# A change to a kernel

A Trainium2 kernel in raw Bass. Each change is traced through the code before it is run; then its result is given, and at the end why.

## The inputs

The reference program's inputs, by name, type and shape:

~~~text
L0_attn_x: float32 [2, 2048, 128]
L0_attn_time_decay: float32 [128]
L0_attn_time_first: float32 [128]
L0_attn_time_shift: float32 [1, 1, 128]
L0_attn_Wk: float32 [128, 128]
L0_attn_Wv: float32 [128, 128]
L0_attn_Wr: float32 [128, 128]
L0_attn_Wck: float32 [512, 128]
L0_attn_Wcv: float32 [128, 512]
L0_attn_Wcr: float32 [128, 128]
L0_attn_ln1_w: float32 [128]
L0_attn_ln1_b: float32 [128]
L0_attn_ln2_w: float32 [128]
L0_attn_ln2_b: float32 [128]
L0_ffn_w1_w: float32 [512, 128]
L0_ffn_w1_s: float32 [512]
L0_ffn_w2_w: float32 [512, 128]
L0_ffn_w2_s: float32 [512]
L0_ffn_h1_w: float32 [512, 512]
L0_ffn_h1_s: float32 [512]
L0_ffn_h2_w: float32 [512, 512]
L0_ffn_h2_s: float32 [512]
L0_ffn_w3_w: float32 [128, 512]
L0_ffn_w3_s: float32 [128]
L1_attn_W_in: float32 [128, 512]
L1_attn_conv_w: float32 [4, 1, 256]
L1_attn_conv_b: float32 [256]
L1_attn_W_x: float32 [256, 96]
L1_attn_W_dt: float32 [64, 256]
L1_attn_b_dt: float32 [256]
L1_attn_A_log: float32 [256, 16]
L1_attn_D: float32 [256]
L1_attn_W_out: float32 [256, 128]
L1_ffn_gate_w: float32 [128, 8]
L1_ffn_gate_b: float32 [8]
L1_ffn_w1: float32 [8, 128, 512]
L1_ffn_w3: float32 [8, 128, 512]
L1_ffn_w2: float32 [8, 512, 128]
~~~

## The kernel

This version passes the check below. Parts that the changes do not touch are left out, as marked.

~~~python
from contextlib import ExitStack, contextmanager
import concourse.bass as bass
from concourse import mybir
F32 = mybir.dt.float32
BF16 = mybir.dt.bfloat16
F16 = mybir.dt.float16
ALU = mybir.AluOpType
ACT = mybir.ActivationFunctionType
AX = mybir.AxisListType
P = 128
B = 2
T = 2048
# ... lines 13 to 15 left out
FC = FFN // P
# ... lines 17 to 21 left out
E = 8
EPS = 1e-5
WS = 64.0
# ... lines 25 to 44 left out
        def sb(name, shape, dt=F32, scope=ctx):
            return scope.enter_context(nc.sbuf_tensor(name, shape, dt))
# ... lines 47 to 117 left out
def finish(nc, ctx, src, outT):
    done = ctx.enter_context(nc.semaphore("out_done"))
# ... lines 120 to 132 left out
def phase_time_mix(nc, G):
    vec, X, XA, G2, col, ds = G.vec, G.X, G.XA, G.G2, G.col, G.ds
    mem = ExitStack()
    with mem:
        def sb(name, shape, dt=F32):
            return mem.enter_context(nc.sbuf_tensor(name, shape, dt))
# ... lines 139 to 162 left out
        S = mem.enter_context(semaphores_of_phase(nc, "tm_", names))
# ... lines 164 to 167 left out
        def _(sp):
            sp.dma_start(X[:, 0, 0:N], G.xT[:, 0, 0:N]).then_inc(S["x_row0"], 16)
            sp.dma_start(X[:, 1, 0:N], G.xT[:, 1, 0:N]).then_inc(S["x_row1"], 16)
            sp.wait_ge(S["x_row1"], 16)
            sp.dma_start(X[:, :, N:2 * N], G.xT[:, :, N:2 * N]).then_inc(G.x_loaded, 16)
            with sp.Fori(2, NT) as t:
                sp.wait_ge(G.x_loaded, t * 16 - 16)
                sp.dma_start(X[:, :, ds(t)], G.xT[:, :, ds(t)]).then_inc(G.x_loaded, 16)
            for dst, src in ((G.cvw[:, :, :], G.cv_w), (G.ternw[:, :, :], G.tern_w), (G.hidw[:, :, :, :], G.hid_w),
                             (G.w3w[:, :], G.w3_w)):
                sp.dma_start(dst, src).then_inc(G.ffn_loaded, 16)
            for dst, src in ((G.ssmw[:, :], G.ssm_w), (G.dtw[:, :], G.dt_w), (G.sel[:, :, :], G.selectors)):
                sp.dma_start(dst, src).then_inc(G.ssm_loaded, 16)
# ... lines 181 to 275 left out
        def _(act):
# ... lines 277 to 287 left out
            def inverse_roots(t):
                for b in range(B):
# ... lines 290 to 292 left out
                    nc.scalar.activation(lnv[:, b, N:2 * N], bank[:], ACT.Ln, bias=G.eps2_c,
                                         scale=1.0 + EPS).then_inc(S["logs"], 1)
# ... lines 295 to 299 left out
                    nc.scalar.activation(rstd[:, b, :], lnv[:, b, :], ACT.Exp, scale=-0.5).then_inc(S["rstd"], 1)
# ... lines 301 to 304 left out
            def ln2_inverse_root(t):
                for b in range(B):
# ... lines 307 to 312 left out
                    nc.scalar.activation(rstd[:, b, 0:N], lnv[:, b, 0:N], ACT.Exp, scale=-0.5).then_inc(S["rstd2"], 1)
# ... lines 314 to 368 left out
        def _(dve):
# ... lines 370 to 431 left out
            def sums(t):
                for b in range(B):
# ... lines 434 to 436 left out
                    nc.vector.tensor_tensor_scan(run[:, b, 2, 1:N + 1], fac[:, b, 0, :], fac[:, b, 1, :],
                                                 run[:, b, 2, 0:1], ALU.mult, ALU.add).then_inc(S["sums"], 1)
# ... lines 439 to 454 left out
            def numerators(t):
                for b in range(B):
                    dve.wait_ge(S["bv"], at(t, b))
                    nc.vector.tensor_tensor_scan(run[:, b, 3, 1:N + 1], fac[:, b, 0, :], bv[:, b, :],
                                                 run[:, b, 3, 0:1], ALU.mult, ALU.add).then_inc(S["numer"], 1)
            def blend(t):
# ... lines 461 to 469 left out
                for b in range(B):
                    dve.wait_ge(S["blend"], at(t, b))
                    nc.vector.tensor_tensor(o[:, b, :], o[:, b, :], run[:, b, 3, 0:N], ALU.add).then_inc(S["shift"], 1)
# ... lines 473 to 505 left out
def phase_ffn(nc, G):
# ... lines 507 to 510 left out
    with mem:
        def sb(name, shape, dt=F32):
            return mem.enter_context(nc.sbuf_tensor(name, shape, dt))
        scaled = sb("scaled2", [P, B, N])
# ... lines 515 to 544 left out
        Y = [mem.enter_context(nc.psum_tensor(f"pY2_{b}", [P, N], F32)) for b in range(B)]
# ... lines 546 to 557 left out
        S = mem.enter_context(semaphores_of_phase(nc, "ffn_", names))
# ... lines 559 to 563 left out
        GROUPS = 2 * B * FC
# ... lines 565 to 577 left out
        def _(pe):
# ... lines 579 to 635 left out
            def head_after(t, g, first):
                for b, f in KEYS_AFTER.get(g, ()):
                    if (b, f) == (0, 0):
                        pe.wait_ge(S["hidden"], nth(t - 1, B - 1, FC - 1))
# ... lines 640 to 645 left out
                if g in (2, 3):
                    if not first:
                        pe.wait_ge(S["scaledC"], at(t - 2, g - 2))
# ... lines 649 to 667 left out
            def body(t, first, last_):
                pe.wait_ge(S["w_low"], TERN)
                for b in range(B):
                    pe.wait_ge(S["z_low"], at(t, b))
                    for f in range(FC):
                        i = b * FC + f
                        if i >= 2:
                            pe.wait_ge(S["hidden"], t * (B * FC) + (i - 1))
# ... lines 676 to 682 left out
                        last.then_inc(S["up"], 1)
# ... lines 684 to 687 left out
                for g in range(GROUPS):
                    layer, b, o = group(g)
                    hi, lo, ready, up = ((A_hi, A_lo, S["hidden_low"], S["up1"]), (B_hi, B_lo, S["gelu1_low"], S["up2"]))[layer]
# ... lines 691 to 694 left out
                    elif BANK[g] < 3:
                        pe.wait_ge(S["hidden"], nth(t, B - 1, FC - 2 + BANK[g] // 2))
# ... lines 697 to 704 left out
                    last.then_inc(up, 1)
                    if not last_:
                        head_after(t + 1, g, first)
                for b in range(B):
                    if not last_:
                        pe.wait_ge(S["normedB"], at(t + 1, b))
                    elif not first:
                        pe.wait_ge(S["scaledC"], at(t - 1, b))
# ... lines 713 to 716 left out
                    last.then_inc(S["down"], 1)
# ... lines 718 to 724 left out
            for c in range(CB):
                pe.wait_ge(S["diag"], c + 1)
                nc.tensor.matmul(R[1 + c][:], G.ones, stage[:, c, :], start=True, stop=True).then_inc(S["spread"], 1)
# ... lines 728 to 743 left out
        def _(act):
            def square(b, src, done, ready, count, scale=1.0):
                act.wait_ge(ready, count)
                nc.scalar.activation(sq[:, b, :], src[:], ACT.Square, scale=scale).then_inc(done, 1)
            def inverse_root(b, src, variance, log, done, count):
# ... lines 749 to 751 left out
                nc.scalar.activation(rstd[:, b, :], lnv[:, b, :], ACT.Exp, scale=-0.5).then_inc(done, 1)
            def weights_high(i):
                w, hi, _ = weights[i]
                nc.scalar.activation(hi, w, ACT.Copy, scale=WS).then_inc(S["w_high"], 1)
            def key_relu(t, b, f, bank):
# ... lines 757 to 760 left out
                nc.scalar.activation(relu[:, i % 2, :], bank[:], ACT.Relu, scale=KS / (WS * WS)).then_inc(S["relus"], 1)
            def gate(t, b):
                act.wait_ge(S["gate_in"], at(t, b))
                nc.scalar.activation(rc[:, b, :], M[b][:], ACT.Tanh, scale=0.5 / WS).then_inc(S["gate"], 1)
# ... lines 765 to 776 left out
            def head():
# ... lines 778 to 780 left out
                nc.scalar.activation(w3_hi[:, :], Y[0][:], ACT.Copy, scale=WS).then_inc(S["w3_high"], 1)
# ... lines 782 to 826 left out
            def body(t, first, last_):
# ... lines 828 to 830 left out
                for b in range(B):
                    for f in range(FC):
                        i = b * FC + f
                        act.wait_ge(S["up"], nth(t, b, f))
                        if i >= 2:
                            act.wait_ge(S["hidden"], t * (B * FC) + (i - 1))
                        nc.scalar.activation(silu[:, i % 2, :], R[2 * (i % 2)][:], ACT.Silu,
                                             scale=col("w1_s", f)).then_inc(S["silus"], 1)
# ... lines 839 to 843 left out
                for g in range(GROUPS):
                    layer, b, o = group(g)
                    scales, up, done, low_before, low = (
                        ("h1_s", S["up1"], S["gelu1"], S["hidden_low"], S["gelu1_low"]),
                        ("h2_s", S["up2"], S["gelu2"], S["gelu1_low"], S["gelu2_low"]))[layer]
                    act.wait_ge(up, nth(t, b, o))
                    act.wait_ge(low if b else low_before, nth(t, b - 1 if b else B - 1, o))
                    nc.scalar.activation(stage[:, o, :], R[BANK[g]][:], ACT.Gelu, scale=col(scales, o)).then_inc(done, 1)
# ... lines 852 to 866 left out
            nc.scalar.activation(mix[:, 0, :], mix[:, 0, :], ACT.Exp, scale=-0.5).then_inc(G.ssm["rstd"], 1)
# ... lines 868 to 911 left out
        def _(dve):
# ... lines 913 to 917 left out
            def scale(b, src, ready, done, count, dst, factor=1.0):
# ... lines 919 to 921 left out
            def add_residual(t, b, scaled_, added):
                dve.wait_ge(scaled_, at(t, b))
                nc.vector.tensor_tensor(X[:, b, ds(t)], X[:, b, ds(t)], scaled[:, b, :], ALU.add).then_inc(added, 1)
            def mixing(t, rows_):
                if not isinstance(t, int) or t:
                    dve.wait_ge(S["keys"], nth(t - 1, B - 1, FC - 1))
                for b in rows_:
                    nc.vector.tensor_scalar(tsg[:, b, :], G2[:, b, ds(t)], col("time_shift"), col("ln2_b"),
                                            ALU.mult, ALU.add).then_inc(S["tsg"], 1)
                for b in rows_:
                    dve.wait_ge(S["tsg"], at(t, b))
                    nc.vector.scalar_tensor_tensor(out=mix[:, b, :], in0=G2[:, b, ds(t, 1)], scalar=G.one_m_ts,
                                                   in1=tsg[:, b, :], op0=ALU.mult, op1=ALU.add).then_inc(S["mixed"], 1)
# ... lines 935 to 952 left out
            def gated(t, b):
                dve.wait_ge(S["values"], at(t, b))
                dve.wait_ge(S["gate"], at(t, b))
                nc.vector.scalar_tensor_tensor(out=rc[:, b, :], in0=rc[:, b, :], scalar=1.0, in1=Y[b][:],
                                               op0=ALU.add, op1=ALU.mult).then_inc(S["gated"], 1)
            def residual(t, b):
                dve.wait_ge(S["gated"], at(t, b))
                nc.vector.scalar_tensor_tensor(out=z[:, b, :], in0=rc[:, b, :], scalar=0.5 / (WS * KS),
                                               in1=XA[:, b, ds(t)], op0=ALU.mult, op1=ALU.add).then_inc(S["residual"], 1)
# ... lines 962 to 1030 left out
            def body(t, first, last_):
                if not first and not last_:
                    mixing(t + 1, range(B))
                for i in range(B * FC + 1):
                    if i < B * FC:
                        b, f = i // FC, i % FC
                        dve.wait_ge(S["silus"], nth(t, b, f))
# ... lines 1038 to 1041 left out
                        nc.vector.scalar_tensor_tensor(out=stage[:, f, :], in0=R[2 * (i % 2) + 1][:],
                                                       scalar=col("w2_s", f), in1=silu[:, i % 2, :],
                                                       op0=ALU.mult, op1=ALU.mult).then_inc(S["hidden"], 1)
                    if i:
                        b, f = (i - 1) // FC, (i - 1) % FC
                        dve.wait_ge(S["hidden"], nth(t, b, f))
# ... lines 1048 to 1083 left out
            for c in range(CB):
                dve.wait_ge(S["spread"], c + 1)
# ... lines 1086 to 1117 left out
def phase_ssm(nc, G):
# ... lines 1119 to 1123 left out
    with mem:
        def sb(name, shape, dt=F32):
            return mem.enter_context(nc.sbuf_tensor(name, shape, dt))
# ... lines 1127 to 1134 left out
        scaled = sb("scaled3", [P, B, N])
# ... lines 1136 to 1151 left out
        S = G.ssm
# ... lines 1153 to 1176 left out
        def _(sp):
            sp.dma_start(G.gatew[:, :], G.gate_w).then_inc(G.gate_loaded, 16)
            w2 = G.moe_w2.rearrange("p (e u) m -> p e (u m)", e=E // 2)
            for i in range(PIECES):
                if i >= 2:
                    sp.wait_ge(S["w_low"], i - 1)
# ... lines 1183 to 1185 left out
        def _(pe):
            def prep(t, b, step):
                if step == 0:
                    wait_past(pe, S["relu"], chunk(t, b, 0) - 1)
                    wait_past(pe, S["scaledC"], at(t, b) - 3)
# ... lines 1191 to 1224 left out
            def next_stage(n):
                i, step = divmod(n, 2)
                if step == 0:
                    pe.wait_ge(S["addedC"], i + 1)
                    if i == 0:
                        pe.wait_ge(S["relu"], NT * B * CB)
                        pe.wait_ge(S["scaledC"], NT * B - 2)
# ... lines 1232 to 1242 left out
            def tail(t, b, step):
                if is_final(t):
                    pe.wait_ge((S["next_parked"], S["next_logs"])[step], EARLY)
                if step == 0:
# ... lines 1247 to 1251 left out
                    last.then_inc(S["down"], 1)
# ... lines 1253 to 1306 left out
        def _(act):
            def inverse_root(variance, log, done, t, b):
# ... lines 1309 to 1311 left out
                nc.scalar.activation(rstd[:, b, :], lnv[:, b, :], ACT.Exp, scale=-0.5).then_inc(done, 1)
            def prep(t, b, step):
# ... lines 1314 to 1349 left out
                elif step == 8:
                    act.wait_ge(S["magnitude"], chunk(t, b, CB - 1))
                    nc.scalar.activation(dtu[:, b, :, :], dtu[:, b, :, :], ACT.Exp, scale=-1.0).then_inc(S["expm"], 1)
# ... lines 1353 to 1355 left out
            def next_stage(n):
                i, step = divmod(n, 2)
                if step == 0:
                    act.wait_ge(S["next_centred"], i + 1)
                    if i == 0:
                        act.wait_ge(S["split3"], NT * B)
                        act.wait_ge(S["scaledC"], NT * B - 2)
# ... lines 1363 to 1367 left out
                else:
# ... lines 1369 to 1371 left out
                    nc.scalar.activation(sq[:, i % 2, :], sq[:, i % 2, :], ACT.Exp, scale=-0.5).then_inc(S["next_rstd"], 1)
            def tail(t, b, step):
                if step == 0:
# ... lines 1375 to 1377 left out
                    act.wait_ge(S["down"], at(t, b))
# ... lines 1379 to 1381 left out
            def decay(t, b, n):
                wait_past(act, S["scan"], slot_before(t, b, n))
                for c in range(CB):
                    last = nc.scalar.activation(dA[:, slot(b, n), c, :], dt[:, b, c, :], ACT.Exp,
                                                scale=negA[:, c, n:n + 1])
# ... lines 1387 to 1405 left out
            def split_weights(t, b, k):
                act.wait_ge(S[f"w_in{k}"], at(t, b) * 16)
                nc.scalar.activation(G.moe_hi[:, piece(t, b, k), :].rearrange("p a m -> p (a m)"), raw[:, k, :], ACT.Copy,
                                     scale=WS).then_inc(S["w_high"], 1)
                nc.scalar.activation(raw[:, k, :], raw[:, k, :], ACT.Copy, scale=WS).then_inc(S["w_scaled"], 1)
# ... lines 1411 to 1429 left out
        def _(pool):
# ... lines 1431 to 1447 left out
            def tail(t, b, step):
                if step == 0:
                    pool.wait_ge(S["y"], chunk(t, b, CB - 1))
                    wait_past(pool, S["down"], at(t, b) - 1)
                    nc.gpsimd.tensor_tensor(ygate[:, :, :], h[b][:, :, :], sgate[b][:, :, :], ALU.mult)\
                      .then_inc(S["ygated"], 1)
                elif step == 1:
                    pool.wait_ge(S["scaledC"], at(t, b))
# ... lines 1456 to 1461 left out
            def keep(t, b, n):
                nc.gpsimd.tensor_copy(carry[:, b, n, :], hs[:, slot(b, n), :, N - 1]).then_inc(S["kept"], 1)
# ... lines 1464 to 1489 left out
        def _(dve):
# ... lines 1491 to 1497 left out
            def tail(t, b, step):
                if step == 0:
                    dve.wait_ge(S["acc"], state(t, b, DST - 1))
                    for c in range(CB):
                        nc.vector.scalar_tensor_tensor(out=h[b][:, c, :], in0=h[b][:, c, :], scalar=col("D", c),
                                                       in1=YB[c][:], op0=ALU.mult, op1=ALU.add).then_inc(S["y"], 1)
                elif step == 1:
                    dve.wait_ge(S["rstdC"], at(t, b))
                    wait_past(dve, S["addedC"], at(t, b) - B)
                    nc.vector.tensor_tensor(scaled[:, b, :], Q[0][:], rstd[:, b, :], ALU.mult)\
                      .then_inc(S["scaledC"], 1)
            def scan(t, b, n):
# ... lines 1510 to 1512 left out
                wait_past(dve, S["kept"], slot_before(t, b, n))
# ... lines 1514 to 1543 left out
            nc.vector.tensor_reduce(wsum[:, :], G.wout, AX.X, ALU.add).then_inc(S["wsum"], 1)
# ... lines 1545 to 1557 left out
            for c in range(CB):
                dve.wait_ge(S["magnitude"], c + 1)
                nc.vector.tensor_scalar(dt[:, 0, c, :], YB[c][:], col("b_dt", c), 0.0, ALU.add, ALU.max)\
# ... lines 1561 to 1563 left out
            nc.vector.tensor_tensor(dt[:, 0, :, :], dt[:, 0, :, :], dtu[:, 0, :, :], ALU.add).then_inc(S["dt"], 1)
# ... lines 1565 to 1569 left out
def phase_moe(nc, G):
    vec, X, ds = G.vec, G.X, G.ds
    mem = ExitStack()
    TC = N // P
    GROUPS = NT * B
    CHUNKS = GROUPS * TC
    PAIRS = 2 * CHUNKS
    ROWS = 2 * P
    TILES = (PAIRS * P + E * (ROWS - 1)) // ROWS
    COLS = 2 * TILES
    UNITS = 2 * TILES
    PARTS = 8
    PP = PAIRS // PARTS
# ... lines 1583 to 1589 stand in the diff
    with mem:
        def sb(name, shape, dt=F32):
# ... lines 1592 to 1605 stand in the diff
        keep = sb("keep4", [P, E, CHUNKS], F16)
        rev = sb("rev4", [P, E])
        sq = sb("sq4", [P, 2, N])
        lnv = rstd = sq
        xn = G.convw[:, :, :, :].rearrange("p c k m -> p c (k m)")
        xt = sb("xt4", [P, 2, TC, 2 * P], F16)
        logits = sb("logits4", [P, E, CHUNKS])
        best = sb("best4", [P, 2, CHUNKS])
        equal = sb("equal4", [P, E, CHUNKS])
        first = sb("first4", [P, CHUNKS])
        picks = sb("picks4", [P, 2, E, CHUNKS])
        gap = sb("gap4", [P, CHUNKS])
        ratio = sb("ratio4", [P, CHUNKS])
        logs2 = sb("logs2_4", [P, CHUNKS])
        share = sb("share4", [P, CHUNKS])
        squared_share = sb("squared_share4", [P, CHUNKS])
        chosen = sb("chosen4", [P, E, CHUNKS], F16)
        so_far = sb("so_far4", [P, E, CHUNKS], F16)
        grid = sb("grid4", [P, E, GRID])
        tiles_of = sb("tiles_of4", [P, E])
        tiles_to = sb("tiles_to4", [P, E])
        tiles_from = sb("tiles_from4", [P, E])
        one8 = sb("one8_4", [P, E])
        place = sb("place4", [P, E, CHUNKS])
# ... lines 1630 to 1635 stand in the diff
        past = sb("past4", [1, TILES, E])
# ... lines 1637 to 1646 stand in the diff
        xn_hi, xn_lo = (g[:, k * PARTED:(k + 1) * PARTED, :, :].rearrange("p s r d -> p s (r d)") for k in range(2))
        x16 = sb("x16_4", [P, 2, 2, ROWS], F16)
        silu = sb("silu4", [P, 2, 2 * ROWS])
        hid = sb("hid4", [P, HR, 2 * ROWS])
        hid_hi = sb("hid_hi4", [P, HR, 2 * ROWS], F16)
        hid_lo = sb("hid_lo4", [P, HR, 2 * ROWS], F16)
        y = sb("y4", [P, YR, 2, P])
        w13_hi, w13_lo = G.moe_hi[:, 0:E, :], G.moe_lo[:, 0:E, :]
        w2_hi, w2_lo = (w[:, E:, :].rearrange("p u m -> p (u m)").rearrange("p (e m) -> p e m", e=E)
                        for w in (G.moe_hi, G.moe_lo))
        room = sb("room4", [P, PAIRS * (P + 3 * COLS)], F16)
        low_hot = room[:, 0:PAIRS * P].rearrange("p (k l) -> p k l", k=PAIRS)
        hot_soon = room[:, PAIRS * P:PAIRS * (P + 3 * SOON)].rearrange("p (k w c) -> p k w c", k=PAIRS, w=3)
        hot_late = room[:, PAIRS * (P + 3 * SOON):].rearrange("p (k w c) -> p k w c", k=PAIRS, w=3)
        back = room[:, 0:2 * PAIRS * P].bitcast(F32).rearrange("p (k c d) -> p k c d", k=2, c=CHUNKS)
        scaled = sq
        total = hid[:, :, :].rearrange("p r (j d) -> p r j d", j=TC)
        sums = sb("sums4", [P, CHUNKS])
        minus = sb("minus4", [P, CHUNKS])
        var = sb("var4", [P, CHUNKS])
        scale = sb("scale4", [P, CHUNKS])
        R1 = mem.enter_context(nc.psum_tensor("pR1_4", [P, 2, N], F32))
        R3 = mem.enter_context(nc.psum_tensor("pR3_4", [P, 2, N], F32))
        XG = mem.enter_context(nc.psum_tensor("pX4", [P, 2, N], F32))
        Y = mem.enter_context(nc.psum_tensor("pY4", [P, 2, N], F32))
        turns = [w[:, :, :].rearrange("p b n -> p (b n)").rearrange("p (j m) -> p j m", j=TC) for w in (R3, Y)]
        scores = XG[:, 0, 0:CHUNKS * E].rearrange("p (c e) -> p e c", e=E)
        rank = XG[:, 1, 0:E * CHUNKS].rearrange("p (e c) -> p e c", e=E)
        counts = R1[:, 0, 0:E]
        listed_soon, listed_late = Y[:, 0, 0:2 * SOON], Y[:, 1, 0:2 * LATE]
        names = ("lanes lanes_in consts "
# ... lines 1678 to 1685 stand in the diff
        def tile_of(i):
            return i % B, ds(i // B)
        def slab(i):
            return slice(i * TC, (i + 1) * TC)
        def late(i):
            return i - EARLY
        @block.sync
        def _(sp):
            by_part = rows.rearrange("(p c) d -> p c d", c=CHUNKS)
            for i in range(GROUPS):
# ... lines 1696 to 1706 stand in the diff
                sp.dma_start(G.outT[:, b, t], X[:, b, t]).then_inc(S["stored"], 16)
            sp.wait_ge(S["stored"], GROUPS * 16)
        @block.tensor
        def _(pe):
            def product(out, w_hi, w_lo, x_hi, x_lo, start, stop):
                nc.tensor.matmul(out, w_hi, x_hi, start=start, stop=False)
                nc.tensor.matmul(out, w_hi, x_lo, start=False, stop=False)
                return nc.tensor.matmul(out, w_lo, x_hi, start=False, stop=stop)
            def centre(i):
                b, t = tile_of(i)
                nc.tensor.matmul(R1[:, i % 2, :], G.centre, X[:, b, t], start=True, stop=True).then_inc(S["centred"], 1)
# ... lines 1718 to 1723 left out
            def score(i):
                if late(i) >= 0:
                    pe.wait_ge(S["normed"], late(i) + 1)
                for j in range(TC):
                    c = i * TC + j
# ... lines 1729 to 1731 left out
            def turn(i):
# ... lines 1733 to 1736 left out
                for j in range(TC):
# ... lines 1738 to 1752 left out
            pe.wait_ge(S["rows_out"], GROUPS)
# ... lines 1754 to 1762 left out
            for q in range(PARTS):
                pe.wait_ge(S["hot_part"], 1)
                pe.wait_ge(S["hot_pair"], 1)
                pe.wait_ge(S["hot_low"], q + 1)
# ... lines 1767 to 1769 left out
            last.then_inc(S["listed"], 1)
            for q in range(QUARTERS):
                pe.wait_ge(S["hot_part"], q + 2)
                pe.wait_ge(S["hot_pair"], q + 2)
# ... lines 1774 to 1776 left out
            last.then_inc(S["listed"], 1)
            def x_turn(i):
                pe.wait_ge(S[f"gathered{i % GR}"], 32 * (i // GR + 1))
                if i >= 2:
                    pe.wait_ge(S["x_in"], i - 1)
# ... lines 1782 to 1785 left out
                last.then_inc(S["x_turned"], 1)
            def of_expert(w, e, m):
                return w[:, bass.ds(e, 1), m].rearrange("p a m -> p (a m)")
            def up(n, e):
                i, u = divmod(n, 2)
                if u == 0:
                    pe.wait_ge(S["x_in"], i + 1)
                if n >= 2:
                    pe.wait_ge(S["hidden"], n - 1)
# ... lines 1795 to 1799 left out
                last.then_inc(S["up"], 1)
            def down(n, e):
                i, u = divmod(n, 2)
                pe.wait_ge(S["hid_low"], n + 1)
                if u == 0 and i >= 2:
                    pe.wait_ge(S["y_out"], i - 1)
# ... lines 1806 to 1815 left out
                last.then_inc(S["down"], 1)
            def expert_of(i):
                return pe.value_load(expert[0:1, i:i + 1], min_val=0, max_val=E - 1)
            pe.wait_ge(S["expert"], 1)
# ... lines 1820 to 1831 left out
            for i in range(GROUPS):
                pe.wait_ge(S["scaledC"], i + 1)
# ... lines 1834 to 1838 left out
                last.then_inc(S["turnedC"], 1)
        @block.scalar
        def _(act):
# ... lines 1842 to 1844 left out
            def inverse_root(i):
# ... lines 1846 to 1848 left out
                nc.scalar.activation(rstd[:, i % 2, :], lnv[:, i % 2, :], ACT.Exp, scale=-0.5).then_inc(S["rstd"], 1)
# ... lines 1850 to 1855 left out
            def put_rows(i):
# ... lines 1857 to 1859 left out
                most = TC // 2 if i < GROUPS - 2 else TC
# ... lines 1861 to 1867 left out
            for i in range(2, GROUPS):
# ... lines 1869 to 1872 left out
            put_rows(GROUPS - 2)
            put_rows(GROUPS - 1)
# ... lines 1875 to 1879 left out
            nc.scalar.activation(share[:, :], logs2[:, :], ACT.Exp, scale=-1.0).then_inc(S["share"], 1)
            act.wait_ge(S["hot_col"], 1)
            nc.scalar.activation(hot_soon[:, :, 1, :], hot_soon[:, :, 0, :], ACT.Identity, scale=part_f[:, 0:1])\
              .then_inc(S["hot_part"], 1)
            for q in range(QUARTERS):
                k = slice(q * QP, (q + 1) * QP)
                act.wait_ge(S["hot_col"], q + 2)
                nc.scalar.activation(hot_late[:, k, 1, :], hot_late[:, k, 0, :], ACT.Identity, scale=part_f[:, 0:1])\
                  .then_inc(S["hot_part"], 1)
            def hid_high(n):
                act.wait_ge(S["hidden"], n + 1)
                if n >= HR:
                    act.wait_ge(S["down"], n - HR + 1)
                nc.scalar.activation(hid_hi[:, n % HR, :], hid[:, n % HR, :], ACT.Copy).then_inc(S["hid_high"], 1)
# ... lines 1894 to 1900 stand in the diff
                i, u = divmod(n, 2)
                act.wait_ge(S["up"], n + 1)
                if n >= 2:
                    act.wait_ge(S["hidden"], n - 1)
                nc.scalar.activation(silu[:, u, :], R1[:, u, :], ACT.Silu, scale=1.0 / WS).then_inc(S["silus"], 1)
                if n >= 1:
                    hid_high(n - 1)
                if u == 0 and i >= 2:
                    put_y(i - 2)
            hid_high(UNITS - 1)
            act.preload_act_table_set("natural_log_exp_and_others")
            put_y(TILES - 2)
            put_y(TILES - 1)
            def spread(i):
                act.wait_ge(S["minus"], i + 1)
                for j in range(TC):
                    c = i * TC + j
                    last = nc.scalar.activation(xn[:, i % 2, j * P:(j + 1) * P], total[:, i % 4, j, :], ACT.Square,
                                                bias=minus[:, c:c + 1], accum_out=var[:, c:c + 1])
                last.then_inc(S["squaredC"], 1)
            def inverse_spread(i):
                act.wait_ge(S["weighted"], i + 1)
                nc.scalar.activation(var[:, slab(i)], var[:, slab(i)], ACT.Ln, bias=G.eps_c, scale=1.0 / P)\
# ... lines 1924 to 1939 stand in the diff
                    pool.wait_ge(S["turned"], i - PARTED + 1)
                nc.gpsimd.tensor_tensor(xn_lo[:, i % PARTED, :], G.normed[i], xn_hi[:, i % PARTED, :], ALU.subtract)\
                  .then_inc(S["xn_low"], 1)
            def gather(i):
                if i >= GR:
                    pool.wait_ge(S["x_turned"], i - GR + 1)
                for r in range(2):
                    nc.gpsimd.indirect_dma_start(
                        g[:, i % GR, r, :], None, rows,
                        bass.IndirectOffsetOnAxis(ap=source[:, 2 * i + r:2 * i + r + 1], axis=0))\
                      .then_inc(S[f"gathered{i % GR}"], 16)
            for r in range(2):
# ... lines 1952 to 1985 stand in the diff
            nc.vector.tensor_copy(ident16[:, :], G.ident).then_inc(S["lanes_in"], 1)
            dve.wait_ge(S["lanes_in"], 2)
            nc.vector.memset(keep[:, :, 0], 0.0)
            nc.vector.tensor_copy(lane_h[:, :], lane_f[:, :])
            nc.vector.tensor_scalar(rev[:, :], lane_f[:, 0:E], -1.0, float(E), ALU.mult, ALU.add)
            nc.vector.tensor_scalar(later[:, :], lane_f[:, :], part_f[:, 0:1], -1.0, ALU.is_le, ALU.mult)\
              .then_inc(S["consts"], 1)
            dve.wait_ge(S["consts"], 1)
            nc.vector.tensor_scalar(part_f[:, :], part_f[:, :], 1.0, None, ALU.add).then_inc(S["lanes_in"], 1)
            def normalise(i):
# ... lines 1996 to 2000 left out
            def put_rows(i):
# ... lines 2002 to 2004 left out
                nc.vector.tensor_copy(xt[:, i % 2, TC // 2:, :], turns[i % 2][:, TC // 2:, :]).then_inc(S["rows_out2"], 1)
# ... lines 2006 to 2009 left out
            gate_b = vec[:, VECS["gate_b"]:VECS["gate_b"] + E].unsqueeze(2).to_broadcast([P, E, CHUNKS])
            rev_all = rev[:, :].unsqueeze(2).to_broadcast([P, E, CHUNKS])
            def over_experts(v):
                return v.unsqueeze(1).to_broadcast([P, E, CHUNKS])
            def last_expert(v):
                return v.rearrange("p e c -> p c e")
            dve.wait_ge(S["scores"], GROUPS)
            nc.vector.tensor_tensor(logits[:, :, :], scores, gate_b, ALU.add).then_inc(S["logits"], 1)
# ... lines 2018 to 2030 left out
            nc.vector.scalar_tensor_tensor(out=logits[:, :, :], in0=picks[:, 0, :, :], scalar=-BIG, in1=logits[:, :, :],
                                           op0=ALU.mult, op1=ALU.add).then_inc(S["masked"], 1)
# ... lines 2033 to 2059 left out
            nc.vector.tensor_reduce(tiles_of[:, :], grid[:, :, :], AX.X, ALU.add).then_inc(S["tiles_of"], 1)
# ... lines 2061 to 2076 left out
            nc.vector.tensor_reduce(pos[:, :].rearrange("p (k c) -> p k c", k=2),
                                    placed[:, :, :, :].rearrange("p k e c -> p k c e"), AX.X, ALU.add)\
              .then_inc(S["pos"], 1)
            dve.wait_ge(S["pos"], 1)
            nc.vector.tensor_copy(pos_i[:, :], pos[:, :]).then_inc(S["pos_i"], 1)
# ... lines 2082 to 2086 left out
            nc.vector.scalar_tensor_tensor(out=low_h[:, :], in0=col_h[:, :], scalar=-float(P), in1=pos[:, :],
                                           op0=ALU.mult, op1=ALU.add).then_inc(S["low_h"], 1)
            dve.wait_ge(S["low_h"], 1)
            def column(hot, k, first_, count):
                n = k.stop - k.start
                nc.vector.tensor_tensor(hot[:, k, 0, :], lane_h[:, first_:first_ + count].unsqueeze(1).to_broadcast([P, n, count]),
                                        col_h[:, k].unsqueeze(2).to_broadcast([P, n, count]), ALU.is_equal)\
                  .then_inc(S["hot_col"], 1)
            def pair(hot, k, count, made):
                dve.wait_ge(S["hot_col"], made)
                nc.vector.tensor_tensor(hot[:, k, 2, :], hot[:, k, 0, :],
                                        lane_h[:, k].unsqueeze(2).to_broadcast([P, k.stop - k.start, count]), ALU.mult)\
                  .then_inc(S["hot_pair"], 1)
            column(hot_soon, slice(0, PAIRS), 0, SOON)
            for q in range(PARTS):
                k = slice(q * PP, (q + 1) * PP)
                nc.vector.tensor_tensor(low_hot[:, k, :], lane_h[:, :].unsqueeze(1).to_broadcast([P, PP, P]),
                                        low_h[:, k].unsqueeze(2).to_broadcast([P, PP, P]), ALU.is_equal)\
                  .then_inc(S["hot_low"], 1)
                if q == 0:
                    pair(hot_soon, slice(0, PAIRS), SOON, 1)
            column(hot_late, slice(0, QP), SOON, LATE)
            def sources(listed, c, n):
                dve.wait_ge(S["listed"], n + 1)
                count = c.stop - c.start
                by_part, by_pair = listed[:, 0:count], listed[:, count:2 * count]
                nc.vector.tensor_scalar(second[:, c], by_pair, float(CHUNKS), -float(CHUNKS), ALU.is_ge, ALU.mult)\
# ... lines 2114 to 2120 stand in the diff
                nc.vector.scalar_tensor_tensor(out=from_f[:, c], in0=from_f[:, c], scalar=-float(CHUNKS), in1=second[:, c],
# ... lines 2122 to 2143 stand in the diff
            dve.wait_ge(S["past"], 1)
            nc.vector.tensor_reduce(expert_f[:, :], past[:, :, :], AX.X, ALU.add).then_inc(S["expert_f"], 1)
# ... lines 2146 to 2152 stand in the diff
                dve.wait_ge(S["x_turned"], i + 1)
                if i >= 2:
                    dve.wait_ge(S["up"], 2 * i - 2)
                nc.vector.tensor_copy(x16[:, i % 2, :, :].rearrange("p w s -> p (w s)"), XG[:, i % 2, :])\
                  .then_inc(S["x_in"], 1)
            def hid_low_part(n):
                dve.wait_ge(S["hid_high"], n + 1)
                if n >= HR:
                    dve.wait_ge(S["down"], n - HR + 1)
                nc.vector.tensor_tensor(hid_lo[:, n % HR, :], hid[:, n % HR, :], hid_hi[:, n % HR, :], ALU.subtract)\
                  .then_inc(S["hid_low"], 1)
            take_x(0)
            for n in range(UNITS):
                i, u = divmod(n, 2)
                dve.wait_ge(S["silus"], n + 1)
                if n >= HR:
                    dve.wait_ge(S["hid_low"], n - HR + 1)
                nc.vector.scalar_tensor_tensor(out=hid[:, n % HR, :], in0=R3[:, u, :], scalar=1.0 / WS,
                                               in1=silu[:, u, :], op0=ALU.mult, op1=ALU.mult).then_inc(S["hidden"], 1)
                if u == 0 and i + 1 < TILES:
                    take_x(i + 1)
                if n >= 1:
# ... lines 2175 to 2181 stand in the diff
                    c = i * TC + j
                    last = nc.vector.scalar_tensor_tensor(out=total[:, i % 4, j, :], in0=back[:, 1, c, :],
                                                          scalar=ratio[:, c:c + 1], in1=back[:, 0, c, :],
                                                          op0=ALU.mult, op1=ALU.add, accum_out=sums[:, c:c + 1])
                last.then_inc(S["summed"], 1)
                dve.wait_ge(S["summed"], i + 1)
                nc.vector.tensor_scalar(minus[:, slab(i)], sums[:, slab(i)], -1.0 / P, None, ALU.mult)\
                  .then_inc(S["minus"], 1)
            def weigh(i):
                dve.wait_ge(S["squaredC"], i + 1)
                nc.vector.tensor_tensor(var[:, slab(i)], var[:, slab(i)], squared_share[:, slab(i)], ALU.mult)\
                  .then_inc(S["weighted"], 1)
            def scale_of(i):
# ... lines 2195 to 2214 stand in the diff
    from concourse.bass_utils import run_bass_kernel_spmd
    a = {k: np.asarray(v) for k, v in inputs.items()}
    def chunks(v):
        return v.reshape(-1, P).T
    def rows(w):
        return w.reshape(-1, P, w.shape[-1]).transpose(1, 0, 2)
    L0, L1, F0, F1 = "L0_attn_", "L1_attn_", "L0_ffn_", "L1_ffn_"
    vecs = np.concatenate([
        a[L0 + "time_first"][:, None], a[L0 + "time_shift"].reshape(P, 1), a[L0 + "ln1_w"][:, None],
        a[L0 + "ln1_b"][:, None], a[L0 + "ln2_w"][:, None], a[L0 + "ln2_b"][:, None],
        chunks(a[F0 + "w1_s"]), chunks(a[F0 + "w2_s"]), chunks(a[F0 + "h1_s"]), chunks(a[F0 + "h2_s"]),
# ... lines 2226 to 2229 left out
    ], axis=1)
    wxs = a[L1 + "W_x"]
    wxs = np.concatenate([wxs[:, 0:DTR]] + [wxs[:, DTR:]] * 3, axis=1)
# ... lines 2233 to 2236 left out
    arrays = {
        "xT": a[L0 + "x"].transpose(2, 0, 1),
        "vecs": vecs,
        "att_w": np.concatenate([a[L0 + w].T for w in ("Wk", "Wv", "Wr", "Wcr", "Wck")], axis=1).reshape(P, 8, P),
        "cv_w": rows(a[L0 + "Wcv"].T),
        "tern_w": np.stack([a[F0 + "w1_w"].T, a[F0 + "w2_w"].T], axis=1),
        "hid_w": np.stack([rows(a[F0 + "h1_w"].T), rows(a[F0 + "h2_w"].T)], axis=1),
        "w3_w": a[F0 + "w3_w"],
        "ssm_w": np.concatenate([a[L1 + "W_in"], rows(wxs).reshape(P, -1), rows(a[L1 + "W_out"]).reshape(P, -1)],
                                axis=1),
        "dt_w": a[L1 + "W_dt"],
        "moe_w13": np.concatenate([a[F1 + "w1"], a[F1 + "w3"]], axis=2).transpose(1, 0, 2),
# ... lines 2249 to 2263 left out
~~~

## The check

Each version is built for the chip and then run in the instruction-level simulator with its race detector on. The run must end, and the outputs must be finite and agree with the reference within bounds. A version can fail by a data race, a semaphore race, a deadlock, NaN or inf, wrong values, a read of memory that it has not written, or a refusal by the build. The simulator fills memory that was never written with NaN and refuses most reads of bytes that still belong to an earlier tile.

## Change 1, to the kernel above

~~~diff
--- before.py
+++ after.py
@@ -1583,7 +1583,7 @@
     QUARTERS = 4
     QP = PAIRS // QUARTERS
     GRID = B * T // ROWS
-    AHEAD, GR, HR, YR = 6, 8, 4, 4
+    AHEAD, GR, HR, YR = 3, 8, 4, 4
     SOON, LATE = 16, COLS - 16
     LAG = 3
     BIG = 1e30
@@ -1592,14 +1592,12 @@
             return mem.enter_context(nc.sbuf_tensor(name, shape, dt))
         I32, U32 = mybir.dt.int32, mybir.dt.uint32
         rows = nc.dram_tensor("moe_rows", (P * CHUNKS, 2 * P), F16, kind="Internal").ap()
-        outs = nc.dram_tensor("moe_outs", (P * (PAIRS + COLS), P), F32, kind="Internal").ap()
+        outs = nc.dram_tensor("moe_outs", (TILES * ROWS, P), F32, kind="Internal").ap()
         lanes = sb("lanes4", [P, P], I32)
         lane_f = sb("lane_f4", [P, P])
         lane_h = sb("lane_h4", [P, P], F16)
         part = sb("part4", [P, 1], I32)
         part_f = sb("part_f4", [P, 1])
-        spare = sb("spare4", [P, COLS], I32)
-        spare_f = sb("spare_f4", [P, COLS])
         ones16 = sb("ones16_4", [P, P], F16)
         ident16 = sb("ident16_4", [P, P], F16)
         later = sb("later4", [P, P], F16)
@@ -1630,6 +1628,7 @@
         placed = sb("placed4", [P, 2, E, CHUNKS])
         pos = sb("pos4", [P, PAIRS])
         pos_i = sb("pos_i4", [P, PAIRS], I32)
+        row_of = sb("row_of4", [P, PAIRS], U32)
         col_i = sb("col_i4", [P, PAIRS], I32)
         col_h = sb("col_h4", [P, PAIRS], F16)
         low_h = sb("low_h4", [P, PAIRS], F16)
@@ -1637,10 +1636,8 @@
         expert_f = sb("expert_f4", [1, TILES])
         expert = sb("expert4", [1, TILES], I32)
         row_f = sb("row_f4", [P, COLS])
-        empty = sb("empty4", [P, COLS])
         second = sb("second4", [P, COLS])
         from_f = sb("from_f4", [P, COLS])
-        to = sb("to4", [P, COLS], U32)
         source = sb("source4", [P, COLS], U32)
         g = sb("g4", [P, GR, 2, 2 * P], F16)
         PARTED = GR // 2
@@ -1678,8 +1675,8 @@
                  "centred squared variance logs rstd normed xn_high xn_low scores turned rows_out rows_out2 rows_in0 rows_in1 "
                  "logits best1 equal1 code1 first1 picks1 masked best2 equal2 code2 first2 picks2 gap ratio logs2 share squared_share "
                  "chosen so_far ranked counted grid tiles_of tiles_to tiles_from place placed pos pos_i col_i col_h low_h "
-                 "past expert_f expert hot_col hot_part hot_pair hot_low listed row_f empty second from_f to source "
-                 "gathered0 gathered1 gathered2 gathered3 gathered4 gathered5 gathered6 gathered7 scattered0 scattered1 scattered2 scattered3 x_turned x_in up silus hidden hid_high hid_low down y_out "
+                 "past expert_f expert hot_col hot_part hot_pair hot_low listed row_f second from_f row_of source "
+                 "gathered0 gathered1 gathered2 gathered3 gathered4 gathered5 gathered6 gathered7 kept0 kept1 kept2 kept3 x_turned x_in up silus hidden hid_high hid_low down y_out "
                  "back0 back1 back2 back3 back4 back5 back6 back7 summed minus squaredC weighted logC rstdC scale scaledC turnedC addedC stored").split()
         S = mem.enter_context(semaphores_of_phase(nc, "moe_", names))
         block = mem.enter_context(nc.Block())
@@ -1696,11 +1693,10 @@
                 sp.wait_ge(S["rows_out"], i + 1)
                 sp.wait_ge(S["rows_out2"], min(i + 1, GROUPS - 2))
                 sp.dma_start(by_part[:, slab(i), :], xt[:, i % 2, :, :]).then_inc(S[f"rows_in{i % 2}"], 16)
-            for r in range(YR):
-                sp.wait_ge(S[f"scattered{r}"], 32 * len(range(r, TILES, YR)))
-            by_pair = outs[0:P * PAIRS, :].rearrange("(p k c) d -> p k c d", k=2, c=CHUNKS)
-            for i in range(GROUPS):
-                sp.dma_start(back[:, :, slab(i), :], by_pair[:, :, slab(i), :]).then_inc(S[f"back{i}"], 16)
+            by_tile = outs.rearrange("(i r p) d -> i p r d", i=TILES, r=2)
+            for i in range(TILES):
+                sp.wait_ge(S["y_out"], i + 1)
+                sp.dma_start(by_tile[i, :, :, :], y[:, i % YR, :, :]).then_inc(S[f"kept{i % YR}"], 16)
             for i in range(GROUPS):
                 b, t = tile_of(i)
                 sp.wait_ge(S["addedC"], i + 1)
@@ -1894,7 +1890,7 @@
             def put_y(i):
                 act.wait_ge(S["down"], 2 * i + 2)
                 if i >= YR:
-                    act.wait_ge(S[f"scattered{i % YR}"], 32 * (i // YR))
+                    act.wait_ge(S[f"kept{i % YR}"], 16 * (i // YR))
                 nc.scalar.activation(y[:, i % YR, :, :].rearrange("p r d -> p (r d)"), Y[:, i % 2, 0:2 * P], ACT.Copy,
                                      scale=1.0 / WS).then_inc(S["y_out"], 1)
             for n in range(UNITS):
@@ -1924,16 +1920,13 @@
                   .then_inc(S["logC"], 1)
                 act.wait_ge(S["logC"], i + 1)
                 nc.scalar.activation(var[:, slab(i)], var[:, slab(i)], ACT.Exp, scale=-0.5).then_inc(S["rstdC"], 1)
-            for i in range(GROUPS + 1):
-                if i < GROUPS:
-                    spread(i)
-                if i >= 1:
-                    inverse_spread(i - 1)
+            for i in range(GROUPS):
+                spread(i)
+                inverse_spread(i)
         @block.gpsimd
         def _(pool):
             nc.gpsimd.iota(lanes[:, :], [[1, P]], base=0, channel_multiplier=0)
-            nc.gpsimd.iota(part[:, :], [[0, 1]], base=0, channel_multiplier=1)
-            nc.gpsimd.iota(spare[:, :], [[P, COLS]], base=P * PAIRS + PAIRS, channel_multiplier=1).then_inc(S["lanes"], 1)
+            nc.gpsimd.iota(part[:, :], [[0, 1]], base=0, channel_multiplier=1).then_inc(S["lanes"], 1)
             for i in range(GROUPS):
                 pool.wait_ge(S["xn_high"], i + 1)
                 if i >= PARTED:
@@ -1952,34 +1945,26 @@
                 pool.wait_ge(S[f"rows_in{r}"], GROUPS // 2 * 16)
             def lists(i):
                 return 1 if 2 * i < SOON else 2
-            for i in range(AHEAD):
+            for i in range(TILES):
                 pool.wait_ge(S["source"], lists(i))
+                if i >= AHEAD:
+                    pool.wait_ge(S["up"], 2 * (i - AHEAD) + 1)
                 gather(i)
-            for i in range(TILES):
-                if i + AHEAD < TILES:
-                    pool.wait_ge(S["source"], lists(i + AHEAD))
-                    gather(i + AHEAD)
-                pool.wait_ge(S["to"], lists(i))
-                pool.wait_ge(S["y_out"], i + 1)
-                for r in range(2):
-                    nc.gpsimd.indirect_dma_start(
-                        outs, bass.IndirectOffsetOnAxis(ap=to[:, 2 * i + r:2 * i + r + 1], axis=0),
-                        y[:, i % YR, r, :], None).then_inc(S[f"scattered{i % YR}"], 16)
+            pool.wait_ge(S["row_of"], 1)
+            for r in range(YR):
+                pool.wait_ge(S[f"kept{r}"], 16 * len(range(r, TILES, YR)))
             for i in range(GROUPS):
-                pool.wait_ge(S["scale"], i + 1)
-                if i >= 2:
-                    pool.wait_ge(S["turnedC"], i - 1)
-                for j in range(TC):
-                    c = i * TC + j
-                    last = nc.gpsimd.tensor_scalar(scaled[:, i % 2, j * P:(j + 1) * P], total[:, i % 4, j, :],
-                                                   minus[:, c:c + 1], scale[:, c:c + 1], ALU.add, ALU.mult)
-                last.then_inc(S["scaledC"], 1)
+                for c in range(i * TC, (i + 1) * TC):
+                    for k in range(2):
+                        nc.gpsimd.indirect_dma_start(
+                            back[:, k, c, :], None, outs,
+                            bass.IndirectOffsetOnAxis(ap=row_of[:, k * CHUNKS + c:k * CHUNKS + c + 1], axis=0))\
+                          .then_inc(S[f"back{i}"], 16)
         @block.vector
         def _(dve):
             dve.wait_ge(S["lanes"], 1)
             nc.vector.tensor_copy(lane_f[:, :], lanes[:, :])
-            nc.vector.tensor_copy(part_f[:, :], part[:, :])
-            nc.vector.tensor_copy(spare_f[:, :], spare[:, :]).then_inc(S["lanes_in"], 1)
+            nc.vector.tensor_copy(part_f[:, :], part[:, :]).then_inc(S["lanes_in"], 1)
             nc.vector.memset(ones16[:, :], 1.0)
             nc.vector.memset(keep[:, :, :], 1.0)
             nc.vector.memset(one8[:, :], 1.0)
@@ -2114,7 +2099,7 @@
                   .then_inc(S["second"], 1)
                 nc.vector.tensor_copy(row_f[:, c], by_pair).then_inc(S["row_f"], 1)
                 dve.wait_ge(S["second"], n + 1)
-                dve.wait_ge(S["row_f"], 2 * n + 1)
+                dve.wait_ge(S["row_f"], n + 1)
                 nc.vector.scalar_tensor_tensor(out=from_f[:, c], in0=by_part, scalar=float(CHUNKS), in1=row_f[:, c],
                                                op0=ALU.mult, op1=ALU.add).then_inc(S["from_f"], 1)
                 dve.wait_ge(S["from_f"], 2 * n + 1)
@@ -2122,22 +2107,11 @@
                                                op0=ALU.add, op1=ALU.add).then_inc(S["from_f"], 1)
                 dve.wait_ge(S["from_f"], 2 * n + 2)
                 nc.vector.tensor_scalar(source[:, c], from_f[:, c], 0.0, None, ALU.max).then_inc(S["source"], 1)
-            def targets(listed, c, n):
-                by_part = listed[:, 0:c.stop - c.start]
-                nc.vector.scalar_tensor_tensor(out=empty[:, c], in0=by_part, scalar=0.0, in1=spare_f[:, c],
-                                               op0=ALU.is_equal, op1=ALU.mult).then_inc(S["empty"], 1)
-                nc.vector.scalar_tensor_tensor(out=row_f[:, c], in0=by_part, scalar=float(PAIRS), in1=row_f[:, c],
-                                               op0=ALU.mult, op1=ALU.add).then_inc(S["row_f"], 1)
-                dve.wait_ge(S["empty"], n + 1)
-                dve.wait_ge(S["row_f"], 2 * n + 2)
-                nc.vector.scalar_tensor_tensor(out=to[:, c], in0=row_f[:, c], scalar=-float(PAIRS), in1=empty[:, c],
-                                               op0=ALU.add, op1=ALU.add).then_inc(S["to"], 1)
             sources(listed_soon, slice(0, SOON), 0)
             for q in range(1, QUARTERS):
                 column(hot_late, slice(q * QP, (q + 1) * QP), SOON, LATE)
                 pair(hot_late, slice((q - 1) * QP, q * QP), LATE, q + 1)
             pair(hot_late, slice((QUARTERS - 1) * QP, PAIRS), LATE, QUARTERS + 1)
-            targets(listed_soon, slice(0, SOON), 0)
             nc.vector.tensor_tensor(past[:, :, :], tiles_to[0:1, :].unsqueeze(1).to_broadcast([1, TILES, E]),
                                     lane_f[0:1, 0:TILES].unsqueeze(2).to_broadcast([1, TILES, E]), ALU.is_le)\
               .then_inc(S["past"], 1)
@@ -2146,7 +2120,7 @@
             dve.wait_ge(S["expert_f"], 1)
             nc.vector.tensor_scalar(expert[:, :], expert_f[:, :], float(E - 1), None, ALU.min).then_inc(S["expert"], 1)
             sources(listed_late, slice(SOON, COLS), 1)
-            targets(listed_late, slice(SOON, COLS), 1)
+            nc.vector.tensor_copy(row_of[:, :], pos[:, :]).then_inc(S["row_of"], 1)
             dve.wait_ge(S["share"], 1)
             nc.vector.tensor_tensor(squared_share[:, :], share[:, :], share[:, :], ALU.mult).then_inc(S["squared_share"], 1)
             def take_x(i):
@@ -2175,7 +2149,7 @@
                     hid_low_part(n - 1)
             hid_low_part(UNITS - 1)
             def add_up(i):
-                dve.wait_ge(S[f"back{i}"], 16)
+                dve.wait_ge(S[f"back{i}"], 2 * TC * 16)
                 if i >= 4:
                     dve.wait_ge(S["scaledC"], i - 3)
                 for j in range(TC):
@@ -2195,20 +2169,26 @@
                 dve.wait_ge(S["rstdC"], i + 1)
                 nc.vector.tensor_tensor(scale[:, slab(i)], var[:, slab(i)], share[:, slab(i)], ALU.mult)\
                   .then_inc(S["scale"], 1)
+            def scale_rows(i):
+                dve.wait_ge(S["scale"], i + 1)
+                if i >= 2:
+                    dve.wait_ge(S["turnedC"], i - 1)
+                for j in range(TC):
+                    c = i * TC + j
+                    last = nc.vector.tensor_scalar(scaled[:, i % 2, j * P:(j + 1) * P], total[:, i % 4, j, :],
+                                                   minus[:, c:c + 1], scale[:, c:c + 1], ALU.add, ALU.mult)
+                last.then_inc(S["scaledC"], 1)
             def add_out(i):
                 b, t = tile_of(i)
                 dve.wait_ge(S["turnedC"], i + 1)
                 nc.vector.tensor_tensor(X[:, b, t], X[:, b, t], R1[:, i % 2, :], ALU.add).then_inc(S["addedC"], 1)
             dve.wait_ge(S["squared_share"], 1)
-            for i in range(GROUPS + 4):
-                if i < GROUPS:
-                    add_up(i)
-                if 1 <= i <= GROUPS:
-                    weigh(i - 1)
-                if 2 <= i <= GROUPS + 1:
-                    scale_of(i - 2)
-                if i >= 4:
-                    add_out(i - 4)
+            for i in range(GROUPS):
+                add_up(i)
+                weigh(i)
+                scale_of(i)
+                scale_rows(i)
+                add_out(i)
 def kernel(**inputs):
     import numpy as np
     import concourse.bacc as bacc
~~~

### Trace

1. Diff in order.
   - AHEAD goes from 6 to 3.
   - `outs` becomes (TILES*ROWS, P), and spare, spare_f, empty and to go.
   - `row_of` U32 [P, PAIRS] arrives.
   - Semaphores: empty, to and scattered0-3 go; row_of and kept0-3 arrive.
   - SP stores whole y tiles to `outs`, and its loads of `back` go.
   - `put_y` waits on kept.
   - The ACT tail becomes serial.
   - Pool loses one iota, gathers under a new throttle, drops scatters and scaling, and gathers `back` through `row_of`.
   - DVE drops spare_f and `targets`, the row_f count changes, and it gains the `row_of` copy, a `back` wait of 2*TC*16 and `scale_rows`; its tail becomes serial.

2. Sizes. GROUPS = 8 (back0 to back7) with B = 2 gives NT = 4, so N = 512, TC = 4, CHUNKS = 32 and PAIRS = 64. TILES = (8192 + 2040)//256 = 39 and COLS = 78. SBUF shrinks by four [P, 78] 4-byte tiles and grows by one [P, 64], so no space sum is needed.

3. Constants on Pool and DVE. The part iota now carries `then_inc(S["lanes"], 1)`, and DVE waits for 1. The part_f copy increments lanes_in once and ident16 once, so `dve.wait_ge(S["lanes_in"], 2)` still matches. No printed line reads spare.

4. Does the row_f count fit? `sources` increments row_f once per call, and the second increment left with `targets`. n = 0 waits for 1 and n = 1 waits for 2, so `n + 1` is right. from_f still gets two increments per call (waits of 1, 2, then 3, 4), and source gets one.

5. Does `row_of` name the row that SP writes? low_h = pos - 128*col_h is compared with lane_h, and col_h is matched against the column number, so pos = 128*col + low. Tile i takes columns 2i and 2i+1 with the row on the partition. `"(i r p) d -> i p r d"` puts y[p, slot, r] at 256i + 128r + p, which is 128*(2i+r) + p: the same number. Lines 2082 to 2086, which form col, are left out, but the comparison fixes the relation. pos is laid out as `"p (k c)"`, and the gather uses `k * CHUNKS + c` into back[:, k, c, :]. Values stay below 9984, exact in fp32 and converted to U32. DVE waited pos >= 1 before pos_i, earlier on its own queue, so the copy reads finished data.

6. Are the gathered rows written? SP stores all 39 tiles of 256 rows, covering all of `outs`. Unfilled places in a tile come from source clamped by max 0, so y there holds the product of a real row and no pair points at it.

7. y slots. put_y(4) waits kept0 >= 16, posted by the store of tile 0. put_y(38) uses slot 2 and waits 16*9, from tiles 2, 6, ... 34, nine stores. SP issues store 4 only after y_out 5, which follows ACT's wait, so no two unfinished stores share a kept semaphore. Pool's last waits are 160, 160, 160 and 144: ten tiles for slots 0 to 2 and nine for slot 3. The Trainium skill says only the full semaphore count means a DMA has landed; these are full counts, so the DRAM reads of `outs` follow its writes.

8. Can the gather throttle lock up? gather(0..2) needs only source 1. gather(3) waits up >= 1, which needs tile 0 only. gather(8) waits source 2, up >= 11 and x_turned >= 1. gather(38) waits up >= 71, the first unit of tile 35. x_turn(i) waits x_in >= i-1, and take_x(i-2) comes after `hidden` of unit 2(i-3), which itself follows that unit's up. Thus whatever PE's left-out loop order, x_turn(i) already needs the up that gather(i) asks for. The source 2 increment stands on DVE before take_x(0) and depends on listed 2, which PE issues before any tile. No cycle appears.

9. Can gathers overwrite live g data? xn_hi and xn_lo share g, but Pool first waits rows_in0 and rows_in1 in full. Slot reuse for i >= 8 waits x_turned. gathered{i%8} receives 32 per visit, and the next visit is issued only after PE's previous wait and turn.

10. `back` lies over `room` (16384 of 23168 fp16 elements). Do the hot tables still have readers? PE's listing matmuls end in listed 2; DVE then raises source 2, and Pool waits for that at i = 8 before the back gathers. DVE and ACT writers of those tables are waited by PE through hot_low, hot_part and hot_pair. The overlay is therefore ordered.

11. back{i}: TC*2 = 8 DMAs each add 16, total 128; DVE waits 2*4*16 = 128. Several are in flight on one semaphore, but only the total is waited for.

12. `total` lies over hid. back completion follows kept, y_out, down and then hid_low and hid_hi readers, so hid is finished with. For i = 4, add_up waits scaledC >= 1, meaning slot 0 has been read by scale_rows(0); ACT's read of it was met by squaredC 1.

13. Serial tail, i = 0: DVE add_up raises minus 1; ACT spread raises squaredC 1; DVE weigh raises weighted 1; ACT runs Ln and Exp and raises rstdC 1; DVE scale_of, then scale_rows after `scale` 1; PE turns; DVE add_out after turnedC 1. Trip 3 and trip 7 repeat the chain with 4 and 8. PE lines 1834 to 1838 are left out, but any wait there for an earlier addedC is already met by the serial order. ACT gets through inverse_spread(i) without needing add_out(i). No circle arises.

14. New reads on DVE in scale_rows. The Trainium skill warns that a same-engine statistic used as the next scalar operand can be stale without a semaphore. `scale` is waited explicitly; minus was waited by ACT before squaredC, which DVE waited; total was covered by summed. scaled shares sq, whose earlier writers and readers finished before expert work. For i >= 2, turnedC i-1 frees the half. SBUF operands are legal on VectorE.

15. R1 banks: add_out reads R1[:, i%2]; PE's next turn writes the other half, and the one after needs scaledC i+3, issued after add_out(i). Final stores wait addedC i+1, and SP reaches them after the last y store. No store wait depends on them.

16. Weighing: no printed line yields a failure. The riskiest new access is the indirect gather of `outs` into `back`, closed by the four full kept waits, the row_of wait and the earlier source 2 wait. Sixty-four gathers are queued on Pool without throttling; the Trainium skill warns of too many descriptors for the Pool queue's carveout, but the printed lines give no count that shows an overflow. The forecast is a pass.

Verdict before the run: it passes the check (chance of passing: 85 in 100).

### Result

The version passed the check. It also gave the right result on a Trainium2 chip.

## Why change 1 passed

A near version deadlocked:

~~~text
DeadlockException: Deadlock detected!
simulate(): machine quiescent with 62 timeline(s) still parked — deadlock:
  core 0 I-14636: parked on SemWait { wait: SyncWait { sync_type: semaphore, id: 204, ant_name: Some("moe_scaledC"), wait_mode: sem_ge_imm, wait_value: Some(1), wait_reg: None }, receive_overhead_ns: 29 }
  core 0 I-15330: parked on SemWait { wait: SyncWait { sync_type: semaphore, id: 198, ant_name: Some("moe_minus"), wait_mode: sem_ge_imm, wait_value: Some(2), wait_reg: None }, receive_overhead_ns: 8 }
[cut]
~~~

From that version to this one:

~~~diff
--- before.py
+++ after.py
@@ -1921,9 +1921,7 @@
                 act.wait_ge(S["logC"], i + 1)
                 nc.scalar.activation(var[:, slab(i)], var[:, slab(i)], ACT.Exp, scale=-0.5).then_inc(S["rstdC"], 1)
-            for i in range(GROUPS + 1):
-                if i < GROUPS:
-                    spread(i)
-                if i >= 1:
-                    inverse_spread(i - 1)
+            for i in range(GROUPS):
+                spread(i)
+                inverse_spread(i)
         @block.gpsimd
         def _(pool):
~~~

The fragile place is the tail, where DVE now runs `add_up(i)`, `weigh(i)`, `scale_of(i)`, `scale_rows(i)`, `add_out(i)` for one group before the next. On DVE, `minus` 2 comes from `add_up(1)`, behind `add_out(0)`. That waits for `turnedC` 1, which PE gives after `scaledC` 1, which follows `scale_of(0)` and its wait for `rstdC` 1.

ACT must therefore raise `rstdC` 1 before it asks for `minus` 2. `spread(i)` followed at once by `inverse_spread(i)` does so.

The near version differs only in this ACT loop. It issued `spread(0)`, `spread(1)`, then `inverse_spread(0)`. `spread(1)` waits for `minus` 2 ahead of the `rstdC` 1 that DVE needs, which closes a circle. The message fits: one instruction is parked on `moe_minus` for 2 (ACT, by the code) and one on `moe_scaledC` for 1 (PE, by the code).

In the kernel before the change the same ACT loop was safe because DVE was skewed too: under `for i in range(GROUPS + 4)`, `add_up(1)` came before `scale_of(0)`. The deciding rule, read from the code, is that a wait on an in-order queue must not stand ahead of the increment on which its own producer depends.

The trace in hindsight. The forecast was right. Step 13 decided it: it walked the serial chain from `minus` 1 to `turnedC` 1 and found no circle, though it did not set the old ACT order against the new DVE loop, which is the failure one edit away.



Steps 5 and 13 met left-out lines, but the printed `is_equal` comparisons and the serial order carried them. Step 16 left open the descriptor load of 64 gathers (8 groups, 4 chunks, 2 picks) on the Pool queue. The right result on the chip settles that for this run.

To carry over. When one engine's software-pipelined loop is made serial per group, check each partner engine's loop for a wait on the next group's value issued ahead of the increment the serial engine needs for this group.
